# A change to a kernel

A Trainium2 kernel in raw Bass. Each change is traced through the code before it is run; then its result is given, and at the end why.

## The inputs

From the reference program:

~~~python
kernel_name = 'mk_seq_postln_d2_jaxref_r4_39dff5'
~~~

The reference program's inputs, by name, type and shape:

~~~text
L0_attn_x: float32 [2, 2048, 256]
L0_attn_wq: float32 [256, 256]
L0_attn_wk: float32 [64, 256]
L0_attn_wv: float32 [64, 256]
L0_attn_wo: float32 [256, 256]
L0_ffn_router_w: float32 [256, 8]
L0_ffn_router_b: float32 [8]
L0_ffn_w_c_fc: float32 [8, 256, 1024]
L0_ffn_b_c_fc: float32 [8, 1, 1024]
L0_ffn_w_gate: float32 [8, 256, 1024]
L0_ffn_b_gate: float32 [8, 1, 1024]
L0_ffn_w_c_proj: float32 [8, 1024, 256]
L0_ffn_b_c_proj: float32 [8, 1, 256]
L1_attn_wq: float32 [256, 256]
L1_attn_w_down: float32 [256, 128]
L1_attn_wk_up: float32 [128, 256]
L1_attn_wv_up: float32 [128, 256]
L1_attn_wo: float32 [256, 256]
L1_ffn_wqkv: float32 [2, 256, 1536]
L1_ffn_q_scale: float32 [2, 64]
L1_ffn_k_scale: float32 [2, 64]
L1_ffn_wo: float32 [2, 512, 256]
L1_ffn_ln_g: float32 [2, 256]
L1_ffn_ln_b: float32 [2, 256]
L1_ffn_w1: float32 [2, 256, 1364]
L1_ffn_b1: float32 [2, 1364]
L1_ffn_w2: float32 [2, 682, 256]
L1_ffn_b2: float32 [2, 256]
~~~

## The kernel

This version passes the check below. Parts that the changes do not touch are left out, as marked.

~~~python
from contextlib import ExitStack
import numpy as np
import concourse.bass as bass
from concourse import mybir
F32 = mybir.dt.float32
F32R = mybir.dt.float32r
BF16 = mybir.dt.bfloat16
U32 = mybir.dt.uint32
ALU = mybir.AluOpType
ACT = mybir.ActivationFunctionType
AX = mybir.AxisListType.X
ds = bass.ds
P = 128
B, S, D = 2, 2048, 256
# ... lines 15 to 29 left out
class Semaphores:
    def __init__(self, nc):
        self.nc, self.taken, self.new = nc, [], []
    def __call__(self, name, first=1):
# ... lines 34 to 36 left out
    def start(self):
        for s, first in self.new:
            if first:
                self.nc.gpsimd.sem_inc(s, first)
# ... lines 41 to 48 left out
def wait_apart(eng, semaphore, value, fence):
    eng.wait_ge(semaphore, value + 1)
    eng.sem_inc(fence, 1)
def layer0_projections(nc, sem, xT, wqT, wkT, wvT, qh, ql, kh, kl, vs):
    NKD = NKV * HD
    STORES = 2 * KC + 2 + SUB
    with ExitStack() as ctx:
# ... lines 56 to 66 left out
        w_in, x_in = sem("A_w_in", 0), [sem(f"A_x_in{u}", 0) for u in range(2)]
# ... lines 68 to 75 left out
        def _(pool):
            for w, src in ((wq, wqT), (wk, wkT), (wv, wvT)):
                pool.dma_start(w[:], src.rearrange("(kc p) n -> p kc n", p=P)).then_inc(w_in, 16)
            with pool.Fori(0, TOK // CH // 2) as pair:
                for u in range(2):
                    wait_apart(pool, x_used, pair * 2 + u + 1, fence)
                    pool.dma_start(x[:, u], xT_v[:, :, ds(pair * (2 * CH) + u * CH, CH)]).then_inc(x_in[u], 16)
        @block.tensor
        def _(pe):
            pe.sem_inc(x_used, 2)
            pe.wait_ge(w_in, 48)
            with pe.Fori(0, TOK // CH // 2) as pair:
                for u in range(2):
                    n = pair * 2 + u
                    pe.wait_ge(x_in[u], pair * 16 + 16)
# ... lines 91 to 152 left out
def attention(nc, sem, tag, nk, page, qh, ql, kh, kl, vs, ident, ot, zeros):
    R = 3 * HD
# ... lines 155 to 165 left out
        whole, outer, middle = ([(SUB * qc + x, x * P, x * P) for x in xs] for xs in ((0,), (1, 3), (2,)))
# ... lines 167 to 173 left out
    NS = len(steps)
    chunk_of = [qc for qc, _ in steps]
    first = [t == 0 or chunk_of[t - 1] != chunk_of[t] for t in range(NS)]
    final = [t == NS - 1 or chunk_of[t + 1] != chunk_of[t] for t in range(NS)]
    order, close = [], {}
# ... lines 179 to 197 left out
    cut = [NE * (t + AHEAD) // NS for t in range(NS + 1)]
    ring = [None] * NE
# ... lines 200 to 205 left out
    number, count = [], {"piece": 0, "diag": 0, "turn": 0}
# ... lines 207 to 215 left out
    after = [[] for _ in range(NE)]
# ... lines 217 to 234 left out
    opening = [(0, e) for e in range(cut[0])]
    with ExitStack() as ctx:
# ... lines 237 to 247 left out
        one = sb("one", [2, CH], F32)
# ... lines 249 to 253 left out
        c_in, ready = sem(tag + "c_in", 0), sem(tag + "ready")
# ... lines 255 to 284 left out
        def _(pool):
            pool.dma_start(idf[:], ident).then_inc(c_in, 16)
# ... lines 287 to 312 left out
            for s in range(2):
                for u in range(2):
                    pool.dma_start(ks[s][64 * u + R:64 * u + R + 2].bitcast(F32).rearrange("r a (c t) -> r (a c) t", t=CH),
                                   one[:].unsqueeze(1).to_broadcast([2, NA * NC4, CH])).then_inc(c_in, 16)
# ... lines 317 to 332 left out
            def split(k, e, clears):
                for kind, c, back in after[e]:
# ... lines 335 to 344 left out
                    pool.tensor_tensor(parts[:, 1], whole, parts[:, 0].bitcast(F32), ALU.subtract).then_inc(m_all, 1)
# ... lines 346 to 396 left out
        def _(pe):
            def free(k, e):
# ... lines 399 to 406 left out
                if kind == "piece":
                    pe.wait_ge(max_done, kk * NP + number[n] + 2)
                elif kind == "diag":
                    pe.wait_ge(d_out, kk * ND + number[n] + 2)
                else:
                    pe.wait_ge(mr_done, (kk - late[n]) * NC4 + number[n] + 2)
            def event(k, e, s):
# ... lines 414 to 428 left out
                for n, (h, q, first, w) in enumerate(parts):
                    rows = slice(64 * (h % 2), 64 * (h % 2) + R)
                    last = pe.matmul(t[:, n * w:(n + 1) * w],
                                     qs[s][rows, q // SUB, h // 2, q % SUB * P:(q % SUB + 1) * P],
                                     ks[s][rows, h // 2 % NA, first:first + w], start=True, stop=True)
                last.then_inc(s_max, 1)
            def weigh(i, s, t):
# ... lines 436 to 440 left out
                if first[t]:
                    pe.wait_ge(o_done, i * NC4 + qc + 1)
                for kb, off, at in parts:
                    for h in range(GRP):
                        last = pe.matmul(po[VW * h:VW * (h + 1), off:CH], v[s][:, kb, h % nk],
                                         p[:, t % PSLOTS, h, at:at + CH - off], start=first[t], stop=final[t],
                                         skip_group_check=True)
                last.then_inc(pv_done, 1)
            def body(i, s, half):
                for t, (qc, parts) in enumerate(steps):
                    if first[t]:
# ... lines 452 to 458 left out
                    for pr in range(2):
                        pe.wait_ge(e_done[pr], i * NS + t + 1)
                        for kb, off, at in parts:
                            for h in (2 * pr, 2 * pr + 1):
                                rows = slice(64 * (h % 2), 64 * (h % 2) + R + 2)
# ... lines 464 to 470 left out
                    elif not static(i, 0):
                        weigh(i - 1, 1 - s, NS - 2 + t)
                    some(2, NE)
            pe.wait_ge(c_in, 16 * CONSTS)
            pe.wait_ge(q_in[0], 16 * LOADS)
            for k, e in opening:
# ... lines 477 to 481 left out
        def _(act):
            def evict(k, e):
# ... lines 484 to 486 left out
                if kind == "diag":
                    d = number[e]
# ... lines 489 to 491 left out
                    act.activation(dm[:, d % DSLOTS], pm[slots[e]][:].rearrange("p (n k) -> p n k", k=P), ACT.Copy
                                   ).then_inc(d_out, 1)
                else:
                    c = number[e]
                    act.wait_ge(mt_done, (k - late[e]) * NC4 + c + 2)
                    act.wait_ge(m_in, (k - late[e]) * (NC4 * 32) + c * 32 + 1)
                    act.activation(mrow[:], pm[slots[e]][0:2 * GRP * SUB, 0:P], ACT.Copy, scale=-1.0).then_inc(mr_done, 1)
            def copy_out(i, qc):
# ... lines 500 to 502 left out
                act.activation(o[:, qc % 2], po[:], ACT.Copy).then_inc(o_done, 1)
            for k, e in opening:
                evict(k, e)
            def body(i, s, half):
                for t, qc in enumerate(chunk_of):
# ... lines 508 to 514 left out
                    if t and first[t - 1]:
                        if qc:
                            copy_out(i, qc - 1)
                        elif not static(i, 0):
# ... lines 519 to 524 left out
        def _(dve):
            def event(k, e):
# ... lines 527 to 534 left out
                for kind, x, back in after[e]:
                    if not exists(k, back):
                        continue
                    if kind == "reduce":
                        qb, u = ring[x][1]
                        d = number[x]
# ... lines 541 to 555 left out
            for k, e in opening:
# ... lines 557 to 562 left out
E_, HID_E = 8, 1024
TOPK = 2
CAP = int(1.2 * TOPK * S // E_)
ROWS = B * CAP
ZW = E_ * ROWS * D // P // 32
class Chain:
    def __init__(self, eng, semaphore, per):
        self.eng, self.sem, self.per, self.n, self.base = eng, semaphore, per, 0, 0
    def start(self, i):
        self.base, self.n = i * self.per, 0
    def link(self, ins):
        self.n += 1
        ins.then_inc(self.sem, 1)
        self.eng.wait_ge(self.sem, self.base + self.n + 1)
    def end(self):
        assert self.n == self.per, self.n
def attention_output(nc, sem, tag, ot, woT, x_src, X, ident, router, xp, inverse):
    with ExitStack() as ctx:
# ... lines 581 to 596 left out
        rw = sb("rw", [P, KC, E_], F32)
        rb = sb("rb", [P, E_], F32)
        pb = [ctx.enter_context(nc.psum_tensor(f"{tag}pb{i}", [P, CH], F32)) for i in range(5)]
        w_in, a_in = sem(tag + "w_in", 0), [sem(f"{tag}a_in{u}", 0) for u in range(2)]
# ... lines 601 to 609 left out
        def chunks(eng, body):
            with eng.Fori(0, B) as b:
                with eng.Fori(0, CPB // 2) as pair:
                    for u in range(2):
                        body(b * CPB + pair * 2 + u, b, pair, u)
        def skewed(eng, first, second, swapped=False):
            def both(n, *nxt):
                if swapped:
                    second(n)
                first(n + 1, *nxt)
# ... lines 620 to 622 left out
            first(0, 0, 0, 0)
            for b in range(B):
                with eng.Fori(0, last) as pair:
# ... lines 626 to 633 left out
        def _(pool):
            pool.dma_start(wo[:], woT.rearrange("(kc p) n -> p kc n", p=P)).then_inc(w_in, 16)
            pool.dma_start(idf[:], ident).then_inc(w_in, 16)
            pool.memset(eps[:], EPS).then_inc(eps_set, 1)
            if router:
                pool.dma_start(rw[:], router[0].rearrange("(kc p) n -> p kc n", p=P)).then_inc(w_in, 16)
                pool.dma_start(rb[:], router[1]).then_inc(w_in, 16)
            if x_src is not None:
                pool.dma_start(X[:], x_src.rearrange("(t p) c -> p t c", p=P)).then_inc(w_in, 16)
# ... lines 643 to 647 left out
            chunks(pool, body)
        @block.tensor
        def _(pe):
            pe.wait_ge(w_in, wcount * 16)
# ... lines 652 to 659 left out
            def logits(n):
                if router:
# ... lines 662 to 668 left out
                    for s in range(SUB):
                        for c in range(KC):
                            last = pe.matmul(pb[4][:, s * E_:(s + 1) * E_], xnT[:, c, s * P:(s + 1) * P], rw[:, c],
# ... lines 672 to 675 left out
        def _(act):
            act.wait_ge(eps_set, 2)
            def body(n, b, pair, u):
# ... lines 679 to 681 left out
                if xp is not None:
                    for s in range(SUB):
                        act.dma_start(xp[ds(b * (S + 1) + pair * (2 * CH) + u * CH + s * P + 1, P), :], xn[:, s]
                                      ).then_inc(st_done, 16)
                act.activation(X[:, ds(n * SUB, SUB), :], xn[:], ACT.Copy).then_inc(x_copied, 1)
            def turned(n):
                if router:
                    act.wait_ge(t_done, n + 2)
                    for c in range(KC):
                        last = act.activation(xnT[:, c], pb[2 + c][:], ACT.Copy)
# ... lines 692 to 694 left out
        def _(dve):
# ... lines 696 to 698 left out
            dve.wait_ge(w_in, wcount * 16)
            def body(n, b, pair, u):
# ... lines 701 to 720 left out
                for s in range(SUB):
                    last = dve.tensor_scalar(xn[:, s], y[:, s], mv[:, s, 0:1], rs[:, s:s + 1], ALU.subtract, ALU.mult)
# ... lines 723 to 727 left out
            def keep_logits(n):
                if router:
                    dve.wait_ge(lg_done, n + 2)
                    dve.tensor_tensor(router[2][:, ds(n * SUB, SUB), :],
                                      pb[4][:, 0:SUB * E_].rearrange("p (s e) -> p s e", e=E_),
                                      rb[:].unsqueeze(1).to_broadcast([P, SUB, E_]), ALU.add).then_inc(lg_kept, 1)
# ... lines 734 to 736 left out
        def _(sp):
            def body(n, b, pair, u):
                sp.wait_ge(c_ready, n + 1)
                for m in range(KC):
                    cols = ds(pair * (2 * CH) + u * CH, CH)
                    o = ot[ds(b * (NH * VW) + m * (NH * VW // KC), NH * VW // KC), cols].rearrange(
                        "(h r) t -> h r t", r=VW)
                    sp.dma_start(num[:, u, m], o[:, 0:HD]).then_inc(a_in[u], 16)
                    sp.dma_start(den[:, u, m], inverse[ds(b * NH + m * (NH // KC), NH // KC), cols].unsqueeze(1)
# ... lines 746 to 751 left out
            chunks(sp, body)
            if xp is not None:
                sp.wait_ge(st_done, 16 * SUB * (TOK // CH) + 1)
def route(nc, sem, LG, tri, iota8, ones, slot_s, slot_g, prob):
    NK = TOPK
    QT = S // P
    SEQ = NK * QT
    with ExitStack() as ctx:
# ... lines 760 to 763 left out
        oh = sb("oh", [P, B, NK, QT, E_], F32)
        trs = sb("trs", [P, P], F32)
        on = sb("on", [P, P], F32)
        io = sb("io", [P, E_], F32)
        ca = sb("ca", [P, B, SEQ, E_], F32)
        cb = sb("cb", [P, B, SEQ, E_], F32)
        pos = sb("pos", [P, B, SEQ, E_], F32)
# ... lines 771 to 779 left out
        c_in, dch, oh_done, cum_done = sem("D_c_in", 0), sem("D_dch"), sem("D_oh"), sem("D_cum")
# ... lines 781 to 784 left out
        def _(sp):
            for dst, src in ((trs, tri), (on, ones), (io, iota8)):
                sp.dma_start(dst[:], src).then_inc(c_in, 16)
        @block.tensor
        def _(pe):
            pe.wait_ge(c_in, 48)
# ... lines 791 to 799 left out
        def _(dve):
# ... lines 801 to 805 left out
            dve.wait_ge(c_in, 48)
# ... lines 807 to 812 left out
            dve.tensor_tensor(dif[:], m8[:, :, 1], m8[:, :, 0], ALU.subtract).then_inc(dif_done, 1)
# ... lines 814 to 816 left out
            for b in range(B):
                for k in range(NK):
                    last = dve.tensor_tensor(
                        oh[:, b, k], io[:].unsqueeze(1).to_broadcast([P, QT, E_]),
                        ixf[:, k, b * QT:(b + 1) * QT].unsqueeze(2).to_broadcast([P, QT, E_]), ALU.is_equal)
            last.then_inc(oh_done, 1)
            dve.wait_ge(cum_done, 2)
            tot = pt[:].rearrange("p (b s e) -> p b s e", b=B, e=E_)
# ... lines 825 to 831 left out
            link(dve.tensor_tensor(pos[:], pc[:].rearrange("p (b s e) -> p b s e", b=B, e=E_), a[:], ALU.add))
            link(dve.tensor_tensor(c[:], pos[:], oh[:].rearrange("p b k t e -> p b (k t) e"), ALU.mult))
            link(dve.tensor_reduce(pf[:].rearrange("p b k t -> p b (k t)"), c[:], AX, ALU.add))
            for b in range(B):
                for k in range(NK):
                    last = dve.tensor_scalar(base[:, b, k], ixf[:, k, b * QT:(b + 1) * QT], float(ROWS),
                                             float(b * CAP - 1), ALU.mult, ALU.add)
            link(last)
            link(dve.tensor_scalar(of[:], pf[:], float(CAP), float(E_ * ROWS), ALU.is_gt, ALU.mult))
# ... lines 841 to 848 left out
HT = HID_E // P
XT = -(-ROWS // P)
LAST = ROWS - (XT - 1) * P
def experts(nc, sem, X, slot_s, ein, eout, wfc, bfc, wgate, bgate, wproj, bproj, ident):
    chunks = [(t, XT // 3 + (t + XT // 3 + 1 == XT)) for t in range(0, XT - 1, XT // 3)]
    NCH = len(chunks)
    WG = 4
    WC = HID_E // WG
    PARTS = ((0, 0), (0, 1), (1, 0))
    def width(t, k):
        return min(ROWS, (t + k) * P) - t * P
    with ExitStack() as ctx:
        sb = lambda n, s, t: ctx.enter_context(nc.sbuf_tensor("E_" + n, s, t))
        wfg = sb("wfg", [P, 2, KC, HID_E], F32)
        wp = sb("wp", [P, HT, D], F32)
        wfg_p = [sb(f"wfg{i}", [P, 2, KC, HID_E], F32R) for i in range(2)]
        wp_p = [sb(f"wp{i}", [P, HT, D], F32R) for i in range(2)]
        bf = sb("bf", [P, 2, HT], F32)
        bg = sb("bg", [P, 2, HT], F32)
        bp = sb("bp", [P, 2, D], F32)
        xin = sb("xin", [P, 2, XT, D], F32)
        xT = [sb(f"xT{i}", [P, KC, CH], F32R) for i in range(2)]
        hs = sb("hs", [P, 2, CH], F32)
        z = sb("z", [P, 2, CH], F32)
        sl = sb("sl", [P, 2, CH], F32)
        a = [sb(f"a{i}", [P, HT, CH], F32R) for i in range(2)]
        ob = sb("ob", [P, SUB, D], F32)
        idf = sb("idf", [P, P], F32)
        pT = [ctx.enter_context(nc.psum_tensor(f"E_pT{i}", [P, CH], F32)) for i in range(2)]
# ... lines 878 to 884 stand in the diff
        z_done, s_done, a_done, o_mm, o_done = sem("E_z"), sem("E_s"), sem("E_a"), sem("E_omm"), sem("E_od")
        o_out, fence = sem("E_out"), sem("E_fence")
        sem.start()
        block = ctx.enter_context(nc.Block())
        W_LOADS, X_LOADS = 6, 2
        @block.gpsimd
        def _(pool):
            def load_weights(e, s):
                for dst, src, kc in ((wfg[:, 0], wfc, KC), (wfg[:, 1], wgate, KC), (wp[:], wproj, HT)):
                    pool.dma_start(dst, src[ds(e * kc * P, kc * P), :].rearrange("(k p) n -> p k n", p=P)
                                   ).then_inc(w_in[s], 16)
                pool.dma_start(bf[:, s], bfc[ds(e * P, P), :]).then_inc(w_in[s], 16)
                pool.dma_start(bg[:, s], bgate[ds(e * P, P), :]).then_inc(w_in[s], 16)
                pool.dma_start(bp[:, s], bproj[ds(e, 1), :].to_broadcast([P, D])).then_inc(w_in[s], 16)
            def load_rows(e, s):
                rows = e * ROWS
                pool.dma_start(xin[:, s, 0:XT - 1], ein[ds(rows, (XT - 1) * P), :].rearrange("(t p) c -> p t c", p=P)
                               ).then_inc(x_in[s], 16)
                pool.dma_start(xin[0:LAST, s, XT - 1], ein[ds(rows + (XT - 1) * P, LAST), :]).then_inc(x_in[s], 16)
            load_weights(0, 0)
            for b in range(B):
                for k in range(TOPK):
# ... lines 907 to 915 stand in the diff
                load_weights(e, s)
            with pool.Fori(0, E_ // 2 - 1) as pair:
                following(pair * 2 + 1, 1)
# ... lines 919 to 933 stand in the diff
        def _(pe):
# ... lines 935 to 941 stand in the diff
                    for j in range(k):
                        r = min(P, ROWS - (t + j) * P)
                        last = pe.transpose(pT[h][:, j * P:j * P + r], xin[0:r, s, t + j, h * P:(h + 1) * P],
                                            idf[0:r, 0:r])
                last.then_inc(t_done, 1)
            def body(pair, s, c, nxt):
                q, (t, k) = number(pair, s, c), chunks[c]
                w = width(t, k)
                pe.wait_ge(xt_done, q + 2)
                for ht in range(HT):
                    if c == 0 and ht * P % WC == 0:
                        pe.wait_ge(wlo_done, (pair * 2 + s) * WG + ht * P // WC + 2)
                    pe.wait_ge(z_done, q * HT + ht + 2)
                    for i, bank in enumerate((pH, pG)):
                        for kc in range(KC):
                            for j, (pw, px) in enumerate(PARTS):
                                last = pe.matmul(bank[ht % 2][:, 0:w], wfg_p[pw][:, i, kc, ht * P:(ht + 1) * P],
                                                 xT[px][:, kc, 0:w], start=kc + j == 0, stop=kc == KC - 1 and j == 2)
                    last.then_inc(hg_done, 1)
                if nxt:
                    turn(*nxt)
                if c == 0:
                    pe.wait_ge(plo_done, (pair * 2 + s) * WG + WG + 1)
                pe.wait_ge(o_done, q + 1)
                for ht in range(HT):
                    pe.wait_ge(a_done, q * HT + ht + 4)
                    for j in range(k):
                        r = min(P, ROWS - (t + j) * P)
                        for i, (pa, pw) in enumerate(PARTS):
                            last = pe.matmul(pO[j // 2][0:r, j % 2 * D:(j % 2 + 1) * D],
                                             a[pa][:, ht, j * P:j * P + r], wp_p[pw][:, ht],
                                             start=j % 2 + ht + i == 0, stop=ht == HT - 1 and i == 2,
                                             skip_group_check=True)
                last.then_inc(o_mm, 1)
            every(pe, turn, body)
        @block.scalar
        def _(act):
            def rows_hi(pair, s, c):
                q, w = number(pair, s, c), width(*chunks[c])
                act.wait_ge(t_done, q + 2)
                act.wait_ge(hg_done, q * HT + 1)
                for h in range(KC):
                    last = act.activation(xT[0][:, h, 0:w], pT[h][:, 0:w], ACT.Copy)
                last.then_inc(xhi_done, 1)
            def silu(q, ht, w):
                act.wait_ge(z_done, q * HT + ht + 4)
# ... lines 988 to 1001 stand in the diff
                                   ).then_inc(hs_done, 1)
                    if ht == 0:
                        act.wait_ge(o_mm, q + 1)
                    else:
                        silu(q, ht - 1, w)
                    if c == 0 and ht < WG:
                        part = slice(ht * (HT // WG), (ht + 1) * (HT // WG))
                        act.activation(wp_p[0][:, part], wp[:, part], ACT.Copy).then_inc(phi_done, 1)
# ... lines 1010 to 1016 stand in the diff
                dve.sem_inc(s, 2)
            def rows_lo(pair, s, c):
                q, w = number(pair, s, c), width(*chunks[c])
                dve.wait_ge(xhi_done, q + 2)
                for h in range(KC):
                    last = dve.tensor_tensor(xT[1][:, h, 0:w], pT[h][:, 0:w], xT[0][:, h, 0:w].bitcast(F32),
                                             ALU.subtract)
                last.then_inc(xt_done, 1)
            def low(q, ht, w):
# ... lines 1026 to 1040 stand in the diff
                    dve.scalar_tensor_tensor(z[:, ht % 2, 0:w], pG[ht % 2][:, 0:w], bg[:, s, ht:ht + 1],
                                             hs[:, ht % 2, 0:w], ALU.add, ALU.mult).then_inc(z_done, 1)
                    if ht:
                        low(q, ht - 1, w)
                    if c == 0 and ht < WG:
                        part = slice(ht * (HT // WG), (ht + 1) * (HT // WG))
                        dve.wait_ge(phi_done, e * WG + ht + 2)
                        dve.tensor_tensor(wp_p[1][:, part], wp[:, part], wp_p[0][:, part].bitcast(F32), ALU.subtract
                                          ).then_inc(plo_done, 1)
                low(q, HT - 1, w)
                if nxt:
                    rows_lo(*nxt)
                dve.wait_ge(o_mm, q + 2)
                dve.wait_ge(o_out, e * (16 * (NCH + 1)) + 16 * c + 1)
                for j in range(k):
# ... lines 1056 to 1065 stand in the diff
                    sp.wait_ge(o_done, e * NCH + c + 2)
                    rows = e * ROWS + t * P
                    whole = k if w == k * P else k - 1
                    sp.dma_start(eout[ds(rows, whole * P), :].rearrange("(t p) c -> p t c", p=P), ob[:, 0:whole]
                                 ).then_inc(o_out, 16)
                    if whole < k:
                        sp.dma_start(eout[ds(rows + whole * P, LAST), :], ob[0:LAST, whole]).then_inc(o_out, 16)
            sp.wait_ge(o_out, 16 * (NCH + 1) * E_ + 1)
def combine_and_project(nc, sem, X, eout, slot_g, prob, cos, sin, wq, wqs, wdown, wk, wks, wv, ident,
                        qh, ql, kh, kl, vs):
    LAT = wdown.shape[1]
    QT = S // P
    RJ = 2 * KC
    STORES = 2 * RJ + SUB
    with ExitStack() as ctx:
        sb = lambda n, s, t: ctx.enter_context(nc.sbuf_tensor("F_" + n, s, t))
        Y = sb("Y", [P, NT, TOPK, D], F32)
        y = sb("y", [P, SUB, D], F32)
        xn = sb("xn", [P, SUB, D], F32)
        xnT = sb("xnT", [P, KC, CH], F32)
        lat = sb("lat", [LAT, CH], F32)
# ... lines 1087 to 1095 left out
        co = sb("co", [P, S], F32)
        si = sb("si", [P, S], F32)
# ... lines 1098 to 1104 left out
        c_in, got, eps_set = sem("F_c_in", 0), [sem(f"F_got{b}", 0) for b in range(B)], sem("F_eps")
# ... lines 1106 to 1112 left out
        def skewed(eng, first, body):
            first(0)
            for b in range(B):
                with eng.Fori(0, CPB - 1) as c:
# ... lines 1117 to 1119 left out
        def chunks(eng, body):
            with eng.Fori(0, B) as b:
                with eng.Fori(0, CPB) as c:
                    body(b * CPB + c, b, c)
        @block.gpsimd
        def _(pool):
            pool.memset(eps[:], EPS).then_inc(eps_set, 1)
            pool.memset(v[:], 1.0).then_inc(eps_set, 1)
            for b in range(B):
                for q in range(QT):
                    for k in range(TOPK):
                        pool.indirect_dma_start(Y[:, b * QT + q, k], None, eout,
                                                bass.IndirectOffsetOnAxis(slot_g[:, b, k, q:q + 1], 0),
                                                bounds_check=E_ * ROWS - 1, oob_is_err=False).then_inc(got[b], 16)
        @block.tensor
        def _(pe):
            pe.wait_ge(c_in, 16 * 9)
# ... lines 1137 to 1171 left out
        def _(act):
            act.wait_ge(eps_set, 3)
            def deviation(n):
# ... lines 1175 to 1177 left out
                act.activation(X[:, ds(n * SUB, SUB), :],
                               xn[:], ACT.Copy).then_inc(x_copied, 1)
            def turned(n):
                act.wait_ge(t_done, n + 2)
                act.wait_ge(r_mm, n * RJ + 1)
                for kc in range(KC):
                    last = act.activation(xnT[:, kc], pb[kc][:], ACT.Copy)
                last.then_inc(xt_done, 1)
            def first(n):
                deviation(n)
                turned(n)
            def body(n, b, c, nxt):
                act.wait_ge(l_done, n + 2)
                act.wait_ge(v_mm, n + 1)
                act.activation(lat[:], pb[2][0:LAT], ACT.Copy).then_inc(lat_done, 1)
# ... lines 1193 to 1195 left out
                for j in range(RJ):
                    act.wait_ge(r_done, n * RJ + j + 2)
                    act.activation(hi[:, j], r[:, j % 2], ACT.Copy).then_inc(hi_done, 1)
# ... lines 1199 to 1201 left out
                for s in range(SUB):
                    last = act.activation(v[:, s, :, 0:HD], pb[(7, 2)[s // 2]][:, s % 2 * D:(s % 2 + 1) * D].rearrange(
                        "p (h e) -> p h e", e=HD), ACT.Copy)
                last.then_inc(v_done, 1)
            skewed(act, first, body)
        @block.vector
        def _(dve):
            ch, cj = Chain(dve, nch, 2 * SUB + 2 + SUB - 1), Chain(dve, jch, RJ)
            dve.wait_ge(c_in, 16 * 9)
            dve.sem_inc(r_read, 2)
            def first(n):
                if isinstance(n, int) and n % CPB == 0:
                    dve.wait_ge(got[n // CPB], 16 * QT * TOPK)
                ch.start(n)
                for s in range(SUB):
                    tile = n * SUB + s
                    t0 = Y[:, ds(tile, 1), 0, :].rearrange("p o c -> p (o c)")
                    ch.link(dve.scalar_tensor_tensor(y[:, s], t0, prob[:, 0, ds(tile, 1)],
                                                     X[:, ds(tile, 1), :].rearrange("p o c -> p (o c)"),
                                                     ALU.mult, ALU.add))
                for s in range(SUB):
                    tile = n * SUB + s
                    t0 = Y[:, ds(tile, 1), 1, :].rearrange("p o c -> p (o c)")
                    ch.link(dve.scalar_tensor_tensor(y[:, s], t0, prob[:, 1, ds(tile, 1)], y[:, s],
                                                     ALU.mult, ALU.add))
                for s in range(SUB):
                    last = dve.bn_stats(st[:, s], y[:, s])
                ch.link(last)
                dve.sem_inc(fence, 1)
                for s in range(SUB):
                    last = dve.bn_aggr(mv[:, s], st[:, s])
                last.then_inc(var_done, 1)
                dve.wait_ge(sd_done, n + 2)
                ch.link(dve.reciprocal(rs[:], sd[:]))
                dve.wait_ge(x_copied, n + 1)
                dve.wait_ge(t_done, n + 1)
                for s in range(SUB):
                    last = dve.tensor_scalar(xn[:, s], y[:, s], mv[:, s, 0:1], rs[:, s:s + 1], ALU.subtract, ALU.mult)
                    if s == SUB - 1:
                        last.then_inc(n_done, 1)
                    else:
                        ch.link(last)
                ch.end()
            def body(n, b, c, nxt):
                if nxt is not None:
                    first(nxt)
                cj.start(n)
                for j in range(RJ):
# ... lines 1250 to 1257 left out
                    last = dve.tensor_tensor(lo[:, j], r[:, j % 2], hi[:, j].bitcast(F32), ALU.subtract)
# ... lines 1259 to 1261 left out
            skewed(dve, first, body)
            dve.wait_ge(x_copied, TOK // CH + 1)
        @block.sync
        def _(sp):
            sp.dma_start(idf[:], ident).then_inc(c_in, 16)
            for n, src in (("q", wq), ("qs", wqs)):
                sp.dma_start(wt[n][:], src.rearrange("(kc p) n -> p kc n", p=P)).then_inc(c_in, 16)
            sp.dma_start(wd[:], wdown.rearrange("(kc p) n -> p kc n", p=P)).then_inc(c_in, 16)
            for n, src in (("k", wk), ("ks", wks), ("v", wv)):
                sp.dma_start(wkt[n][:], src).then_inc(c_in, 16)
            sp.dma_start(co[:], cos).then_inc(c_in, 16)
            sp.dma_start(si[:], sin).then_inc(c_in, 16)
# ... lines 1274 to 1284 left out
            chunks(sp, body)
# ... lines 1286 to 1288 left out
WIN = S // P
# ... lines 1290 to 1293 left out
PADS = S + 1
PADW = S + P
PAIRS = INNER // P
def tiles(eng, body):
    with eng.Fori(0, B) as b:
        with eng.Fori(0, WIN // 2) as pair:
            for u in range(2):
                body(b * WIN + pair * 2 + u, b, pair * 2 + u, b * (WIN // 2) + pair, u)
def local_projections(nc, sem, tag, xp, wqkv, tab, scales, ident, qT, kT, ve):
# ... lines 1303 to 1306 left out
    with ExitStack() as ctx:
# ... lines 1308 to 1317 left out
        R = sb("R", [P, 2, WIN, LD], F32)
# ... lines 1319 to 1333 left out
        w_in, id_in, tab_in = [sem(f"{tag}w_in{i}", 0) for i in range(KC)], sem(tag + "id_in", 0), sem(tag + "tab_in", 0)
        h_in, v_set = [sem(f"{tag}h_in{u}", 0) for u in range(2)], sem(tag + "vs")
        t_done, hi_done, ht_done = sem(tag + "t", 2), sem(tag + "hi"), sem(tag + "ht")
        whi_done, wlo_done, qk_mm, v_mm = sem(tag + "whi"), sem(tag + "wlo"), sem(tag + "qkmm"), sem(tag + "vmm", 2)
# ... lines 1338 to 1347 left out
        def _(sp):
            sp.dma_start(w[:, 0], wqkv[0:P, :]).then_inc(w_in[0], 16)
            sp.dma_start(w[:, 1], wqkv[P:2 * P, :]).then_inc(w_in[1], 16)
# ... lines 1351 to 1371 left out
            for b in range(B):
# ... lines 1373 to 1377 left out
                with sp.Fori(1, M - 1) as m:
# ... lines 1379 to 1393 left out
        def _(pe):
# ... lines 1395 to 1425 left out
            pe.wait_ge(wlo_done, 1 + KC)
            for b in range(B):
# ... lines 1428 to 1432 left out
                with pe.Fori(1, M - 1) as m:
# ... lines 1434 to 1447 left out
        def _(act):
            for kc in range(KC):
                act.wait_ge(w_in[kc], 16)
                act.activation(whi[:, kc], w[:, kc], ACT.Copy).then_inc(whi_done, 1)
            def take(b, w_, u):
# ... lines 1453 to 1455 left out
                act.activation(hhi[:, u].rearrange("p k t -> p (k t)"), ph[:, 0:D], ACT.Copy).then_inc(hi_done, 1)
            def project(b, w_, q, u):
# ... lines 1458 to 1463 left out
                act.activation(v[:, u, :, 0:LD], pv[:].rearrange("p (h e) -> p h e", e=LD), ACT.Copy
# ... lines 1465 to 1467 left out
            def turn(b, w_, q, u):
                act.wait_ge(qt_done, w_ + b * WIN + 3)
                act.wait_ge(qk_out[u], q * 32 + 1)
                act.activation(tT[:, u].rearrange("p j g t -> p j (g t)"), pt[:], ACT.Copy).then_inc(ev_done, 1)
# ... lines 1472 to 1474 left out
            for b in range(B):
# ... lines 1476 to 1480 left out
                with act.Fori(1, M - 1) as m:
# ... lines 1482 to 1519 left out
        def _(dve):
# ... lines 1521 to 1523 left out
            for kc in range(KC):
                dve.wait_ge(whi_done, 2 + kc)
                dve.tensor_tensor(wlo[:, kc], w[:, kc], whi[:, kc].bitcast(F32), ALU.subtract).then_inc(wlo_done, 1)
# ... lines 1527 to 1581 left out
def local_attention(nc, sem, tag, qT, kT, ve, wo, masks, ident, X, xp):
# ... lines 1583 to 1585 left out
    with ExitStack() as ctx:
# ... lines 1587 to 1605 left out
        mk_in, id_in, w_in = sem(tag + "mk_in", 0), sem(tag + "id_in", 0), sem(tag + "w_in", 0)
# ... lines 1607 to 1632 left out
        def _(pool):
            pool.dma_start(mk[:], masks.rearrange("(w p) k -> p w k", p=P)).then_inc(mk_in, 16)
            pool.dma_start(idf[:], ident).then_inc(id_in, 16)
            pool.dma_start(w[:], wo.rearrange("(g p) n -> p g n", p=P)).then_inc(w_in, 16)
# ... lines 1637 to 1672 left out
        def _(pe):
# ... lines 1674 to 1719 left out
            def first():
                scores(0, 0, 0)
                pe.wait_ge(id_in, 16)
                pe.wait_ge(w_in, 16)
            skewed(pe, first, body, lambda n, m, u: project(n))
        @block.scalar
        def _(act):
# ... lines 1727 to 1732 left out
            def evict(r, done):
                act.wait_ge(t_done, done)
                act.activation(pT[:, r].rearrange("p i s t -> p (i s t)"), pP[0][:], ACT.Copy).then_inc(te_done[0], 1)
            def result(n, u):
                act.wait_ge(x_done, n + 1)
                act.activation(X[:, ds(n - 1, 1), :], xn[:, 1 - u:2 - u], ACT.Copy).then_inc(xc, 1)
            def first():
                exps(0, 0, 0)
                exps(0, 0, 1)
# ... lines 1742 to 1752 left out
        def _(dve):
# ... lines 1754 to 1776 left out
            def first():
                dve.wait_ge(mk_in, 16)
                maxima(0, 0)
                for j in range(2):
                    invert(0, 0, j)
# ... lines 1782 to 1796 left out
def gated_unit(nc, sem, tag, xp, lng, lnb, w1, b1a, b1g, w2, b2, ident, X, xp_out, xp_first, out):
    NCK = TOK // CH
    final = out is not None
    with ExitStack() as ctx:
# ... lines 1801 to 1835 left out
        c_in, id_in = sem(tag + "c_in", 0), sem(tag + "id_in", 0)
# ... lines 1837 to 1863 left out
        def _(pool):
# ... lines 1865 to 1878 left out
            for dst, src in ((g_[:], lng), (b_[:], lnb), (ba[:], b1a), (bg[:], b1g), (bb[:], b2)):
                pool.dma_start(dst, src).then_inc(c_in, 16)
# ... lines 1881 to 1950 left out
        def _(act):
# ... lines 1952 to 1965 left out
            def high(n, j):
                r = rows(j)
                act.wait_ge(hid_done, n * FT + j + 4)
                act.activation(hid[0][0:r, j], hidf[0:r, j % 2], ACT.Copy).then_inc(hi_done, 1)
# ... lines 1970 to 1975 left out
            def result(n, u):
                act.wait_ge(y_done, n + 2)
                act.activation(X[:, ds(n * SUB, SUB), :], y2[:, u], ACT.Copy).then_inc(xc, 1)
# ... lines 1979 to 2000 left out
            act.activation(W1p[0][:, 0], W1[:, 0], ACT.Copy).then_inc(w1_hi, 1)
# ... lines 2002 to 2004 left out
            act.activation(W1p[0][:, 1], W1[:, 1], ACT.Copy).then_inc(w1_hi, 1)
            act.wait_ge(c_in, 16 * 5)
# ... lines 2007 to 2018 left out
        def _(dve):
# ... lines 2020 to 2038 left out
            def turned_low(n):
                dve.wait_ge(ht_hi, n + 2)
                dve.tensor_tensor(hT[1][:], hTf[:], hT[0][:].bitcast(F32), ALU.subtract).then_inc(xt_done, 1)
# ... lines 2042 to 2098 left out
            def w1_low(kc):
                dve.wait_ge(w1_hi, 2 + kc)
                dve.tensor_tensor(W1p[1][:, kc], W1[:, kc], W1p[0][:, kc].bitcast(F32), ALU.subtract).then_inc(w1_lo, 1)
# ... lines 2102 to 2111 left out
            dve.wait_ge(c_in, 16 * 5)
# ... lines 2113 to 2131 left out
def build(nc, d, out):
    with ExitStack() as ctx:
        sem = Semaphores(nc)
        keep = lambda n, s, t=F32: ctx.enter_context(nc.sbuf_tensor(n, s, t))
        scratch = lambda n, s: nc.dram_tensor(n, s, F32).ap()
# ... lines 2137 to 2142 left out
        ein, eout = scratch("ein", (E_ * ROWS, D)), scratch("eout", (E_ * ROWS, D))
# ... lines 2144 to 2157 left out
        experts(nc, sem, X, slot_s, ein, eout, d["w_fc"], d["b_fc"], d["w_gate"], d["b_gate"], d["w_proj"], d["b_proj"],
# ... lines 2159 to 2184 left out
    before = np.where(i[None, :] < i[:, None], NEG, 0.0)
# ... lines 2186 to 2189 left out
    pair = i % HD // 2
# ... lines 2191 to 2205 left out
def laid_out(v):
# ... lines 2207 to 2211 left out
    cols = lambda w: w.reshape(-1, P).T
# ... lines 2213 to 2246 left out
~~~

## The check

Each version is built for the chip and then run in the instruction-level simulator with its race detector on. The run must end, and the outputs must be finite and agree with the reference within bounds. A version can fail by a data race, a semaphore race, a deadlock, NaN or inf, wrong values, a read of memory that it has not written, or a refusal by the build. The simulator fills memory that was never written with NaN and refuses most reads of bytes that still belong to an earlier tile.

## Change 1, to the kernel above

~~~diff
--- before.py
+++ after.py
@@ -878,7 +878,8 @@
         pH = [ctx.enter_context(nc.psum_tensor(f"E_pH{i}", [P, CH], F32)) for i in range(2)]
         pG = [ctx.enter_context(nc.psum_tensor(f"E_pG{i}", [P, CH], F32)) for i in range(2)]
         pO = [ctx.enter_context(nc.psum_tensor(f"E_pO{i}", [P, CH], F32)) for i in range(2)]
-        c_in, sent = sem("E_c_in", 0), sem("E_sent", 0)
+        c_in, sent = sem("E_c_in", 0), [sem(f"E_sent{b}", 0) for b in range(B)]
+        x_first = sem("E_x_first", 0)
         w_in, x_in = [sem(f"E_w_in{i}", 0) for i in range(2)], [sem(f"E_x_in{i}", 0) for i in range(2)]
         whi_done, wlo_done, phi_done, plo_done = sem("E_whi"), sem("E_wlo"), sem("E_phi"), sem("E_plo")
         t_done, xhi_done, xt_done, hg_done, hs_done = sem("E_t"), sem("E_xhi"), sem("E_xt"), sem("E_hg"), sem("E_hs")
@@ -907,9 +908,7 @@
                     for q in range(S // P):
                         pool.indirect_dma_start(ein, bass.IndirectOffsetOnAxis(slot_s[:, b, k, q:q + 1], 0),
                                                 X[:, b * (S // P) + q], None, bounds_check=E_ * ROWS - 1,
-                                                oob_is_err=False).then_inc(sent, 16)
-            pool.wait_ge(sent, 16 * B * TOPK * (S // P))
-            load_rows(0, 0)
+                                                oob_is_err=False).then_inc(sent[b], 16)
             def following(e, s):
                 wait_apart(pool, plo_done, e * WG, fence)
                 load_rows(e, s)
@@ -919,15 +918,18 @@
                 following(pair * 2 + 2, 0)
             following(E_ - 1, 1)
         def every(eng, first, body):
-            def two(pair, last):
+            def two(pair, last=False):
                 for s in range(2):
                     for c in range(NCH):
                         nxt = (pair, s, c + 1) if c < NCH - 1 else (pair, 1, 0) if s == 0 else (pair + 1, 0, 0)
                         body(pair, s, c, None if last and s == 1 and c == NCH - 1 else nxt)
             first(0, 0, 0)
-            with eng.Fori(0, E_ // 2 - 1) as pair:
-                two(pair, False)
+            two(0)
+            with eng.Fori(1, E_ // 2 - 1) as pair:
+                two(pair)
             two(E_ // 2 - 1, True)
+        def opening(pair, s):
+            return isinstance(pair, int) and pair == 0 and s == 0
         def number(pair, s, c):
             return pair * (2 * NCH) + s * NCH + c
         @block.tensor
@@ -935,7 +937,9 @@
             pe.wait_ge(c_in, 16)
             def turn(pair, s, c):
                 t, k = chunks[c]
-                if c == 0:
+                if opening(pair, s) and c == 0:
+                    pe.wait_ge(x_first, 16)
+                elif c == 0 or opening(pair, s) and c == 1:
                     pe.wait_ge(x_in[s], pair * (16 * X_LOADS) + 16 * X_LOADS)
                 pe.wait_ge(xt_done, number(pair, s, c) + 1)
                 for h in range(KC):
@@ -988,14 +992,19 @@
                 act.wait_ge(a_done, q * HT + ht + 2)
                 act.activation(a[0][:, ht, 0:w], z[:, ht % 2, 0:w], ACT.Silu)
                 act.activation(sl[:, ht % 2, 0:w], z[:, ht % 2, 0:w], ACT.Silu).then_inc(s_done, 1)
+            def weights_hi(pair, s):
+                act.wait_ge(w_in[s], pair * (16 * W_LOADS) + 16 * W_LOADS)
+                act.wait_ge(hg_done, number(pair, s, 0) * HT + 1)
+                for g in range(WG):
+                    cols = slice(g * WC, (g + 1) * WC)
+                    act.activation(wfg_p[0][:, :, :, cols], wfg[:, :, :, cols], ACT.Copy).then_inc(whi_done, 1)
+            def first(pair, s, c):
+                weights_hi(pair, s)
+                rows_hi(pair, s, c)
             def body(pair, s, c, nxt):
                 q, w = number(pair, s, c), width(*chunks[c])
-                if c == 0:
-                    act.wait_ge(w_in[s], pair * (16 * W_LOADS) + 16 * W_LOADS)
-                    act.wait_ge(hg_done, q * HT + 1)
-                    for g in range(WG):
-                        cols = slice(g * WC, (g + 1) * WC)
-                        act.activation(wfg_p[0][:, :, :, cols], wfg[:, :, :, cols], ACT.Copy).then_inc(whi_done, 1)
+                if c == 0 and not opening(pair, s):
+                    weights_hi(pair, s)
                 for ht in range(HT):
                     act.wait_ge(hg_done, q * HT + ht + 2)
                     act.activation(hs[:, ht % 2, 0:w], pH[ht % 2][:, 0:w], ACT.Identity, bias=bf[:, s, ht:ht + 1]
@@ -1010,7 +1019,7 @@
                 silu(q, HT - 1, w)
                 if nxt:
                     rows_hi(*nxt)
-            every(act, rows_hi, body)
+            every(act, first, body)
         @block.vector
         def _(dve):
             for s in (z_done, a_done, s_done):
@@ -1026,15 +1035,20 @@
                 dve.wait_ge(s_done, q * HT + ht + 4)
                 dve.tensor_tensor(a[1][:, ht, 0:w], sl[:, ht % 2, 0:w], a[0][:, ht, 0:w].bitcast(F32), ALU.subtract
                                   ).then_inc(a_done, 1)
+            def weights_lo(pair, s):
+                for g in range(WG):
+                    cols = slice(g * WC, (g + 1) * WC)
+                    dve.wait_ge(whi_done, (pair * 2 + s) * WG + g + 2)
+                    dve.tensor_tensor(wfg_p[1][:, :, :, cols], wfg[:, :, :, cols],
+                                      wfg_p[0][:, :, :, cols].bitcast(F32), ALU.subtract).then_inc(wlo_done, 1)
+            def first(pair, s, c):
+                weights_lo(pair, s)
+                rows_lo(pair, s, c)
             def body(pair, s, c, nxt):
                 q, (t, k) = number(pair, s, c), chunks[c]
                 e, w = pair * 2 + s, width(t, k)
-                if c == 0:
-                    for g in range(WG):
-                        cols = slice(g * WC, (g + 1) * WC)
-                        dve.wait_ge(whi_done, e * WG + g + 2)
-                        dve.tensor_tensor(wfg_p[1][:, :, :, cols], wfg[:, :, :, cols],
-                                          wfg_p[0][:, :, :, cols].bitcast(F32), ALU.subtract).then_inc(wlo_done, 1)
+                if c == 0 and not opening(pair, s):
+                    weights_lo(pair, s)
                 for ht in range(HT):
                     dve.wait_ge(hs_done, q * HT + ht + 2)
                     dve.wait_ge(s_done, q * HT + ht + 2)
@@ -1056,10 +1070,19 @@
                     r = min(P, ROWS - (t + j) * P)
                     last = dve.tensor_tensor(ob[0:r, j], pO[j // 2][0:r, j % 2 * D:(j % 2 + 1) * D], bp[0:r, s], ALU.add)
                 last.then_inc(o_done, 1)
-            every(dve, rows_lo, body)
+            every(dve, first, body)
         @block.sync
         def _(sp):
             sp.dma_start(idf[:], ident).then_inc(c_in, 16)
+            early = chunks[0][1]
+            for b in range(B):
+                sp.wait_ge(sent[b], 16 * TOPK * (S // P))
+                if b == 0:
+                    sp.dma_start(xin[:, 0, 0:early], ein[0:early * P, :].rearrange("(t p) c -> p t c", p=P)
+                                 ).then_inc(x_first, 16)
+            sp.dma_start(xin[:, 0, early:XT - 1], ein[early * P:(XT - 1) * P, :].rearrange("(t p) c -> p t c", p=P)
+                         ).then_inc(x_in[0], 16)
+            sp.dma_start(xin[0:LAST, 0, XT - 1], ein[(XT - 1) * P:ROWS, :]).then_inc(x_in[0], 16)
             with sp.Fori(0, E_) as e:
                 for c, (t, k) in enumerate(chunks):
                     w = width(t, k)
~~~

### Trace

1. Hunks in order.
 - `sent` becomes two semaphores, one per batch, and `x_first` is new.
 - The scatters increment `sent[b]`. Pool loses `wait_ge(sent, ...)` and `load_rows(0, 0)`.
 - `every` peels pair 0 out of the Fori, and `opening` is new.
 - PE `turn` waits on `x_first` for chunk 0 of expert 0, and on `x_in[0]` for chunk 1.
 - Act's weight split moves into `weights_hi`, which for expert 0 runs before `rows_hi`.
 - DVE does the same with `weights_lo`.
 - SP waits on `sent[b]` and issues the first `xin[:, 0]` loads: three tiles on `x_first`, the rest on `x_in[0]`.

2. Constants. 1.2*2*2048 = 4915.2, and floor division by 8 gives 614, so CAP = 614 and ROWS = 1228. XT = 10 and LAST = 1228 - 1152 = 76. `chunks` is (0,3), (3,3), (6,4), so NCH = 3 and `early` = 3. The early load takes `ein` rows 0 to 383.

3. Shapes of the SP loads. Tiles 0..2 come from rows 0..383, tiles 3..8 from rows 384..1151, and tile 9 from 76 rows. Together they cover exactly what `load_rows(0, 0)` covered. Two increments of 16 reach `x_in[0]`, which matches X_LOADS = 2. DRAM to SBUF with equal dtypes is legal from SP.

4. Does the early load read rows that batch 1 still writes? `base` is `e*ROWS + b*CAP - 1` plus a position counted from 1, so batch 1 of expert 0 starts at row 614. Dropped tokens get E_*ROWS added and fall outside `bounds_check`. Rows 0..383 belong to batch 0, whose 32 scatters SP awaits with `16 * TOPK * (S // P)` = 512. By actual addresses this is disjoint. Whether a detector takes an indirect write as the whole of `ein` is not shown. The zero fill of unused rows is in lines left out.

5. Loop trips. `two(0)` runs pair 0, Fori(1, 3) runs pairs 1 and 2, and `two(3, True)` ends. The last `nxt` of pair 0 is (1, 0, 0). `opening` is false there, so `turn` waits for `x_in[0]` >= 64, which is the second load into slot 0. With a register pair, `isinstance` is false. In pair 3 the last `nxt` is None. Semaphore formulas still use the real pair number, so counts remain in step.

6. Can the new order hang? Act's `first` waits for `w_in[0]` >= 96, then for `hg_done` >= 1, which the initial value meets. It produces four `whi_done`. DVE waits for 2..5 of those, then for `xhi_done` >= 2. Act's `rows_hi` waits for `t_done` >= 2 from PE, which needs only `c_in`, `x_first` and `xt_done` >= 1. No wait points back, so there is no cycle. Weights for later experts keep their place at c == 0.

7. PE chunk 1: `turn(0, 0, 1)` waits for `x_in[0]` >= 32. Chunk 2 follows that on the same engine, and tile 9 is inside the 32. Can Pool's second use of `x_in[0]` meet this wait? `following(2, 0)` waits for `plo_done` >= 9, meaning expert 1's four low parts. Those need expert 1's `hg_done` from PE, which comes after `turn(0, 0, 1)`. That closes both the semaphore question and the reuse of `xin[:, 0]`.

8. The removed Pool wait guarded more than `load_rows(0, 0)`. Everything Pool issued afterwards also stood behind `16 * B * TOPK * (S // P)`. Next comes `following(1, 1)`: `wait_apart(pool, plo_done, e * WG, fence)` with e = 1 waits for `plo_done` >= 5, and then `load_rows(1, 1)` reads `ein` rows 1228..2455. Batch 1's scatters write rows 1842..2455 of that range. Does `plo_done` = 5 imply `sent[1]`?

9. Following it back: `plo_done` starts at 1 and gets its four increments in DVE `body(0, 0, 0)` for ht 0..3. That body needs `hs_done`, `s_done` and `phi_done` from Act, and through them `hg_done` for ht 0..3 of chunk 0. PE produces those after `xt_done` >= 2, `wlo_done` and `z_done`. Chunk 0's transposes waited on `x_first` alone, whose chain contains `sent[0]` only.

10. The `x_in[0]` wait, the only one on an engine path that carries `sent[1]`, sits in `turn(*nxt)`, after the whole ht loop of PE body(0, 0, 0). `hg_done` for ht 0..3 was signalled before it. So `plo_done` = 5 can be reached with `sent[1]` incomplete, and SP's wait on `sent[1]` orders nothing for Pool.

11. Does Pool's own queue close this? The scatters of batch 1 and `load_rows(1, 1)` are both issued from Pool. The Trainium skill's DMA page says that two DMAs through the same engine are not ordered: a later one can read stale bytes, and only the completion semaphore orders a dependent DMA. Pool waits on no completion of `sent[1]`. The scatter writes and this read overlap on rows 1842..2455 of `ein` without an ordering path. In time the scatters are likely finished long before, so the values would probably be right. The fault is the missing order.

12. Later experts: `following(2, 0)` needs expert 1's products, which come after PE's `x_in[0]` wait and thus after `sent[1]`, so from expert 2 on the order holds. Only the expert 1 rows are exposed.

13. Remaining places. SP's `o_out` and `ob` are untouched. `X` is read by the scatters, and SP awaits both batches before the block ends. Two added semaphores are small against the 256 on the core, of which some are reserved, though the running total is not printed.

14. Weighing: no deadlock, count error or shape error was found. The one solid fault is the unordered pair of step 11, present on every schedule as a missing edge. A doubt remains whether the detector treats one Pool queue as ordered. The forecast is a data race on `ein` between batch 1's scatters and expert 1's row load.

Verdict before the run: it fails with a data race (chance of passing: 23 in 100).

### Result

The version failed with a data race.

~~~text
RaceCondition: Single-core race (core 0)
READ(ein) without proper synchronization with prior op WRITE(ein) that updates E_sent1 to 16, but this READ only waited on E_sent1 >= 0 since its last clear or decrement (9 increments before that are not counted). Both are SDMA packets (numbered per (queue, engine) ring, over the whole run, in the order their producers registered them): prior is packet #163 on SWDGE queue 0 (qPoolDynamic) engine 0; current is packets on SWDGE queue 0 (qPoolDynamic) engines 0,1,2,3,4,5,6,7,8,9,10,11,12,13,14,15 (#195 on engine 0): one is a single packet on engine 0 and the other is sprayed over several engines, [cut]
Prior Instruction I-11112 :  PL DMACopy out=[dt.float32@ein_set:[[256, 9824], [1, 256]]] in=[dt.float32@X_set+4096:[[8192, 128], [1, 256]], dt.uint32@slot_s_set+32:[[64, 128], [1, 1]], R[Pool_val_9823_11110]] queue=qPoolDynamic mode=Copy oob_is_err=False cce_op=AluOpType.bypass single_packet=False ant_dge_precooked=False  update:S[E_sent1]+=16
Current Instruction I-11227 :  PL DMACopy out=[dt.float32@E_xin_set+2560:[[5120, 128], [256, 9], [1, 256]], R64[Pool_bcreg0_lo:Pool_bcreg0_hi]] in=[dt.float32@ein_set:R[Pool_tmp_11225][[256, 128], [32768, 9], [1, 256]], R64[Pool_bcreg0_lo:Pool_bcreg0_hi]] queue=qPoolDynamic mode=Copy oob_is_err=True cce_op=AluOpType.bypass single_packet=False ant_dge_precooked=False  update:S[E_x_in1]+=16
~~~

## Trying a fix

Steps 8 to 11 found this fault. The prior WRITE, I-11112, is batch 1's first scatter, taking `E_sent1` to 16; the READ, I-11227, is `load_rows(1, 1)` into `xin`, updating `E_x_in1`. Pool must await `sent` before that read; the message is cut after its engine list.

~~~diff
--- before.py
+++ after.py
@@ -910,4 +910,6 @@
                                                 X[:, b * (S // P) + q], None, bounds_check=E_ * ROWS - 1,
                                                 oob_is_err=False).then_inc(sent[b], 16)
+            for b in range(B):
+                pool.wait_ge(sent[b], 16 * TOPK * (S // P))
             def following(e, s):
                 wait_apart(pool, plo_done, e * WG, fence)
~~~

Each batch issues 2 * 16 = 32 scatters, so both semaphores reach 512, and Pool then reads `ein` only after every scatter has landed. All scatters and expert 0's weight loads are issued before the waits, and SP's early load does not depend on Pool's waits, so no cycle appears. The remaining risk is the early load of rows 0 to 383 beside batch 1's scatters, whose printed output pattern spans all 9824 rows; it was not what this run reported. Chance of passing: 86 in 100.

The patched version stopped with an error in the simulator.

~~~text
RuntimeError: Attempt to update semaphore #112 E_x_in0 in software dma but it must start at 0 and instead its value is 32
~~~

### A second try, on top of the first

The reported `ein` race is gone, and a second fault that it hid now shows. SP's two new loads, `xin[:, 0, early:XT - 1]` and `xin[0:LAST, 0, XT - 1]`, raise `x_in[0]` by 16 each, to 32. The first Pool DMA on it is now `load_rows` in `following(pair * 2 + 2, 0)`, because change 1 removed `load_rows(0, 0)`; the simulator requires zero there. SP's loads need their own semaphore, `x_rest`; sharing `x_first` would mix them into the wait for 16. PE's chunk 1 then waits for `x_rest` at 32, and expert 2's wait on `x_in[0]` drops from 64 to 32, expert 4's to 64, expert 6's to 96. Slot 1 keeps its counts. No other printed semaphore of `experts` takes DMA increments from both SP and Pool.

~~~diff
--- before.py
+++ after.py
@@ -880,5 +880,5 @@
         pO = [ctx.enter_context(nc.psum_tensor(f"E_pO{i}", [P, CH], F32)) for i in range(2)]
         c_in, sent = sem("E_c_in", 0), [sem(f"E_sent{b}", 0) for b in range(B)]
-        x_first = sem("E_x_first", 0)
+        x_first, x_rest = sem("E_x_first", 0), sem("E_x_rest", 0)
         w_in, x_in = [sem(f"E_w_in{i}", 0) for i in range(2)], [sem(f"E_x_in{i}", 0) for i in range(2)]
         whi_done, wlo_done, phi_done, plo_done = sem("E_whi"), sem("E_wlo"), sem("E_phi"), sem("E_plo")
@@ -942,6 +942,8 @@
                 if opening(pair, s) and c == 0:
                     pe.wait_ge(x_first, 16)
-                elif c == 0 or opening(pair, s) and c == 1:
-                    pe.wait_ge(x_in[s], pair * (16 * X_LOADS) + 16 * X_LOADS)
+                elif opening(pair, s) and c == 1:
+                    pe.wait_ge(x_rest, 16 * X_LOADS)
+                elif c == 0:
+                    pe.wait_ge(x_in[s], pair * (16 * X_LOADS) + 16 * X_LOADS * s)
                 pe.wait_ge(xt_done, number(pair, s, c) + 1)
                 for h in range(KC):
@@ -1084,6 +1086,6 @@
                                  ).then_inc(x_first, 16)
             sp.dma_start(xin[:, 0, early:XT - 1], ein[early * P:(XT - 1) * P, :].rearrange("(t p) c -> p t c", p=P)
-                         ).then_inc(x_in[0], 16)
-            sp.dma_start(xin[0:LAST, 0, XT - 1], ein[(XT - 1) * P:ROWS, :]).then_inc(x_in[0], 16)
+                         ).then_inc(x_rest, 16)
+            sp.dma_start(xin[0:LAST, 0, XT - 1], ein[(XT - 1) * P:ROWS, :]).then_inc(x_rest, 16)
             with sp.Fori(0, E_) as e:
                 for c, (t, k) in enumerate(chunks):
~~~

`x_in[0]` is now raised by Pool alone and is zero at its first software DMA. Its count before pair p is 32 * p, which matches `pair * 32 + 32 * s` for s = 0, while s = 1 keeps the old value. Chunk 1 still waits for all remaining tiles. The run got as far as expert 2's row load, so the earlier paths held. One more semaphore, and faults in later sections, are the remaining risks; both look small. Chance of passing: 90 in 100.

The patched version passed the check.

The pass confirms both repairs together: Pool waits for `sent[1]` before `load_rows(1, 1)`, and `x_in[0]` is raised by Pool alone. The patch cures both faults in the check, though the patched version was not run on a chip. The wait on `sent[0]` adds no needed order, since `x_first` already carries it. SP keeps the early loads; of the change, the removal of Pool's wait on the scatters is taken back.

## Why change 1 failed

Two rules decide the case. On the Trainium skill's DMA page, a shared queue or engine does not order a DMA's read after an earlier DMA's write, so the reading DMA needs the first's completion semaphore. Before the change, Pool's `pool.wait_ge(sent, 16 * B * TOPK * (S // P))` gave that order to every later Pool DMA. By that rule a chip could read stale rows too. Not run on a chip.

The second rule is on the same page's list for kernel authors: a DMA semaphore must be 0 at its first DMA use. The simulator applies it to the first software DMA that updates the semaphore, so increments from SP's hardware DMAs may not come first, even if the total is right. Before the change `load_rows(0, 0)` made Pool the first and only engine to raise `x_in[0]`. Moving that load to SP under the same name broke this.

The trace in hindsight. Steps 8 to 11 decided the race. Step 10 is false in "the only one on an engine path that carries `sent[1]`". DVE's `wait_ge(o_out, e * (16 * (NCH + 1)) + 16 * c + 1)` carries it too: at e = 0, c = 1 it needs 17, and SP stores only after waiting for `sent[1]`. That wait comes after `plo_done` = 5, so the finding stands.

The trace missed the second fault. Step 3 matched the total on `x_in[0]` to `X_LOADS` = 2 and called the loads legal from SP, but did not ask which engine raises the semaphore first. Step 7 is false in "Pool's second use of `x_in[0]`": with `load_rows(0, 0)` gone, `following(2, 0)` holds Pool's first. It called the semaphore question closed from the order of waits and increments alone, and step 14 counted one solid fault where there were two.

The result settles the doubt in step 14: the detector does not take one Pool queue as ordering this read after the earlier write. Step 4's doubt about the early read of `ein` did not show in the patched version, which keeps that read behind `sent[0]` alone. Step 4's zero fill rested on left-out lines.

To carry over. When a completion wait is moved from one issuing engine to another, list every later DMA on the old engine that touches the same bytes, and find for each a wait that carries the full completion count. Sharing the queue with the writer is no substitute. When a DMA itself moves from Pool to SP, check that its semaphore is still 0 at the first Pool DMA that raises it. If it is not, give the moved DMA a semaphore of its own and recount the waits on the old one.
